# A change to a kernel

A Trainium2 kernel in Tile. Each change is traced through the code before it is run; then its result is given, and at the end why.

## The inputs

From the reference program:

~~~python
kernel_name = 'mk_flamingo_gated_d4_seqx_r8_c030b7'
~~~

The reference program's inputs, by name, type and shape:

~~~text
x: float32 [4, 256, 256]
ctx_512: float32 [4, 256, 64]
g_xattn: float32 [4]
g_ffn: float32 [4]
L0_xattn_W_k: float32 [64, 64]
L0_xattn_b_k: float32 [64]
L0_xattn_ln_gamma: float32 [256]
L0_xattn_ln_beta: float32 [256]
L0_ffn_gate_w: float32 [256, 8]
L0_ffn_gate_b: float32 [8]
L0_ffn_expert_w: float32 [8, 256, 256]
L0_ffn_expert_b: float32 [8, 256]
L1_xattn_Wq: float32 [256, 256]
L1_xattn_Wkv_expand: float32 [512, 64]
L1_xattn_Wout: float32 [256, 256]
L1_ffn_w_gate: float32 [1024, 256]
L1_ffn_w_up: float32 [1024, 256]
L1_ffn_w_down: float32 [256, 1024]
L2_xattn_Wq: float32 [64, 64]
L2_xattn_Wk: float32 [64, 64]
L2_xattn_gamma_raw: float32 []
L2_ffn_w12: float32 [8, 256, 256]
L2_ffn_w3: float32 [8, 256, 128]
L2_ffn_router_w: float32 [8, 256]
L2_ffn_expert_bias: float32 [8]
L2_ffn_sw1: float32 [1024, 256]
L2_ffn_sw2: float32 [1024, 256]
L2_ffn_sw3: float32 [256, 1024]
L3_ffn_W_router: float32 [8, 256]
L3_ffn_W_sgate: float32 [1, 256]
L3_ffn_Ws_gate_up: float32 [256, 1408]
L3_ffn_Ws_down: float32 [704, 256]
L3_ffn_We_gate_up: float32 [8, 256, 352]
L3_ffn_We_down: float32 [8, 176, 256]
~~~

## The kernel

This version passes the check below. Parts that the changes do not touch are left out, as marked.

~~~python
from contextlib import ExitStack, contextmanager
import numpy as np
import concourse.bass as bass
import concourse.tile as tile
from concourse import mybir
from concourse._compat import with_exitstack
from concourse.masks import make_identity
F32 = mybir.dt.float32
BF16 = mybir.dt.bfloat16
U32 = mybir.dt.uint32
AF = mybir.ActivationFunctionType
ALU = mybir.AluOpType
AX = mybir.AxisListType
PSUM = bass.MemoryType.PSUM
P = 128
B, S, D, C = 4, 256, 256, 64
NT = B * S // P
HT = NT // 2
TH = HT * P
KC = D // P
E = 8
H1, D1 = 16, 16
# ... lines 23 to 25 left out
TOPK2 = int(S * 0.3)
SH2, RT2 = 1024, 128
SH3, RT3 = 704, 176
RH3 = RT3 // 2
ROUND = 12582912.0
NEG = -1.0e30
LOWEST = -3.0e38
# ... lines 33 to 35 left out
CW_Q2 = CW_V1 + H1 * (D1 + 1)
CW_K2 = CW_Q2 + C
CW_END = CW_K2 + C
CHUNKS2S = [P] * (SH2 // P)
CHUNKS2R = [RT2] * E
CHUNKS3S = [min(P, SH3 - c) for c in range(0, SH3, P)]
CHUNKS3R = [RH3] * (2 * E)
@with_exitstack
def flamingo(ctx: ExitStack, tc: tile.TileContext, a: dict, out: bass.AP):
    nc = tc.nc
    const = ctx.enter_context(tc.tile_pool(name="const", bufs=1))
    wpool = ctx.enter_context(tc.tile_pool(name="wpool", bufs=13))
    xtp = ctx.enter_context(tc.tile_pool(name="xtp", bufs=2))
    xnp = ctx.enter_context(tc.tile_pool(name="xnp", bufs=6))
    tmp = ctx.enter_context(tc.tile_pool(name="tmp", bufs=4))
    small = ctx.enter_context(tc.tile_pool(name="small", bufs=4))
    pools = {}
    @contextmanager
    def psum(stage, singles, doubles):
        with ExitStack() as both:
            for n, bufs in ((1, singles), (2, doubles)):
                if bufs:
                    pools[n] = both.enter_context(
                        tc.tile_pool(name=f"ps{n}_{stage}", bufs=bufs, space=PSUM, reuse_waits="tile")
                    )
            yield
    def bank(dtype=F32):
        return pools[1].tile([P, 512 if dtype == F32 else 1024], dtype, tag="b1", name="b1")
    def banks():
        return pools[2].tile([P, 2, 512], F32, tag="b2", name="b2")
    stage = ctx.enter_context(ExitStack())
    stage.enter_context(psum("l0", 4, 2))
    def sm(shape, name, dtype=F32):
        return small.tile([P, *shape], dtype, tag=name, name=name)
    def t512(name):
        return tmp.tile([P, 512], F32, tag="t512", name=name)
    turn = [0]
    def evac(dst, src):
        turn[0] ^= 1
        if turn[0]:
            nc.vector.tensor_copy(dst, src)
        else:
            nc.scalar.copy(dst, src)
    def weights(src, width):
        w = wpool.tile([P, 1024], F32, tag="w", name="w")
        nc.sync.dma_start(w[:, :width], src)
        return w
    x = []
    xv = a["x"].rearrange("b (t p) d -> (b t) p d", p=P)
    for t in range(NT):
        xt = const.tile([P, D], F32, tag=f"x{t}", name=f"x{t}")
        nc.sync.dma_start(xt, xv[t])
        x.append(xt)
    ctxA = const.tile([C + 1, B * S], F32, tag="ctxA", name="ctxA")
    nc.sync.dma_start(ctxA, a["ctxA"])
    cw = const.tile([C + 1, CW_END], F32, tag="cw", name="cw")
    nc.sync.dma_start(cw, a["cw"])
    gates = const.tile([P, 2, 4], F32, tag="gates", name="gates")
    nc.sync.dma_start(gates[:, 0, :], a["g_xattn"].partition_broadcast(P))
    nc.sync.dma_start(gates[:, 1, :], a["g_ffn"].partition_broadcast(P))
    rows = const.tile([P, 2, D], F32, tag="rows", name="rows")
    nc.sync.dma_start(rows[:, 0, :], a["ln_gamma"].partition_broadcast(P))
    nc.sync.dma_start(rows[:, 1, :], a["ln_beta"].partition_broadcast(P))
    router = const.tile([P, KC, 3 * E + 1], F32, tag="router", name="router")
    nc.sync.dma_start(router, a["router"])
    rbias = const.tile([P, 2, E], F32, tag="rbias", name="rbias")
    nc.sync.dma_start(rbias[:, 0, :], a["gate_b"].partition_broadcast(P))
    nc.sync.dma_start(rbias[:, 1, :], a["expert_bias"].partition_broadcast(P))
    gam = const.tile([P, 1], F32, tag="gam", name="gam")
    nc.sync.dma_start(gam, a["gamma_raw"].partition_broadcast(P))
    had = const.tile([P, P], F32, tag="had", name="had")
    nc.sync.dma_start(had, a["hadamard"])
    ident = const.tile([P, P], F32, tag="ident", name="ident")
    make_identity(nc, ident)
    identb = const.tile([P, P], BF16, tag="identb", name="identb")
    nc.vector.tensor_copy(identb, ident)
    ones = const.tile([P, P], F32, tag="ones", name="ones")
    nc.gpsimd.memset(ones, 1.0)
    neghalf = const.tile([P, HT], F32, tag="neghalf", name="neghalf")
    nc.gpsimd.memset(neghalf, -0.5)
    iota = const.tile([P, E], F32, tag="iota", name="iota")
    nc.gpsimd.iota(iota, [[1, E]], base=0, channel_multiplier=0, allow_small_or_imprecise_dtypes=True)
    cmask = const.tile([P, 2, 3, P], BF16, tag="cmask", name="cmask")
    nc.gpsimd.memset(cmask, 0.0)
    for side, sign in ((0, -1), (1, 1)):
        for blk in (0, 2):
            nc.gpsimd.affine_select(
                out=cmask[:, side, blk, :], in_=cmask[:, side, blk, :], pattern=[[sign, P]],
                compare_op=ALU.is_ge, fill=NEG, base=0, channel_multiplier=-sign,
            )
    nc.scalar.activation(gates, gates, AF.Tanh)
    def gate(kind, layer):
        return gates[:, kind, layer : layer + 1]
    def layernorm(h):
        mv = sm([HT, 2], "ln_mv")
        for i in range(HT):
            st = sm([6], "ln_st")
            nc.vector.bn_stats(st, x[h * HT + i])
            nc.vector.bn_aggr(mv[:, i, :], st)
        ve = sm([HT], "ln_ve")
        nc.vector.tensor_scalar_add(ve, mv[:, :, 1], 1e-5)
        rstd = sm([HT], "ln_rstd")
        nc.gpsimd.tensor_tensor(rstd, ve, neghalf, ALU.pow)
        tiles = []
        for i in range(HT):
            xn = xnp.tile([P, D], F32, tag="xn", name="xn")
            nc.vector.tensor_scalar(
                xn, x[h * HT + i], mv[:, i, 0:1], rstd[:, i : i + 1], ALU.subtract, ALU.mult
            )
            tiles.append(xn)
        return tiles
    def transposed(tiles):
        xt = xtp.tile([P, KC, TH], F32, tag="xnT", name="xnT")
        for kc in range(KC):
            pt = bank()
            for i, xn in enumerate(tiles):
                nc.tensor.transpose(pt[:, i * P : (i + 1) * P], xn[:, kc * P : (kc + 1) * P], ident)
            evac(xt[:, kc, :], pt)
        return xt
    def project(dst, lhs, rhs):
        for kc in range(KC):
            nc.tensor.matmul(dst, lhs(kc), rhs(kc), start=kc == 0, stop=kc == KC - 1)
    def route(xt, c0, n):
        pl = bank()[:, : HT * n].rearrange("p (t e) -> p t e", e=n)
        for i in range(HT):
            project(
                pl[:, i, :], lambda kc: xt[:, kc, i * P : (i + 1) * P], lambda kc: router[:, kc, c0 : c0 + n]
            )
        return pl
    def top2(vals):
        m8 = sm([HT, E], "top_m8")
        i8 = sm([HT, E], "top_i8", U32)
        for i in range(HT):
            nc.vector.max(out=m8[:, i, :], in_=vals[:, i, :])
            nc.vector.max_index(out=i8[:, i, :], in_max=m8[:, i, :], in_values=vals[:, i, :])
        at = sm([HT, 2], "top_at")
        nc.vector.tensor_copy(at, i8[:, :, 0:2])
        mask = sm([HT, E], "top_mask")
        other = sm([HT, E], "top_other")
        io = iota.unsqueeze(1).to_broadcast([P, HT, E])
        nc.vector.tensor_tensor(mask, io, at[:, :, 0:1].to_broadcast([P, HT, E]), ALU.is_equal)
        nc.vector.tensor_tensor(other, io, at[:, :, 1:2].to_broadcast([P, HT, E]), ALU.is_equal)
        nc.vector.tensor_add(mask, mask, other)
        return mask
    def add_scaled(t, val, scale):
        nc.vector.scalar_tensor_tensor(x[t], val, scale, x[t], ALU.mult, ALU.add)
    def swiglu(dst, w, hs, xt):
        pg = banks()
        for side in range(2):
            project(
                pg[:hs, side, :],
                lambda kc: w[:, (side * KC + kc) * hs : (side * KC + kc + 1) * hs],
                lambda kc: xt[:, kc, :],
            )
        sil = t512("sil")
        nc.scalar.activation(sil[:hs, :], pg[:hs, 0, :], AF.Silu)
        nc.vector.tensor_mul(dst, pg[:hs, 1, :], sil[:hs, :])
    def swiglu_ffn(pool, xts, name, shared, routed, per_expert, shared_scale, combine):
        ws = [(weights(a[name + "_s"][j, :, : 4 * hs + D], 4 * hs + D), hs) for j, hs in enumerate(shared)]
        for h in range(2):
            hT = pool.tile([P, len(shared), TH], F32, tag="hT", name="hT")
            for j, (w, hs) in enumerate(ws):
                swiglu(hT[:hs, j, :], w, hs, xts[h])
            for i in range(HT):
                po = bank()[:, :D]
                for j, (w, hs) in enumerate(ws):
                    nc.tensor.matmul(
                        po, hT[:hs, j, i * P : (i + 1) * P], w[:hs, 4 * hs : 4 * hs + D],
                        start=j == 0, stop=j == len(ws) - 1,
                    )
                add_scaled(h * HT + i, po, shared_scale(h, i))
        for e in range(E):
            js = range(e * per_expert, (e + 1) * per_expert)
            ws = [(weights(a[name + "_r"][j, :, : 4 * routed[j] + D], 4 * routed[j] + D), routed[j]) for j in js]
            for h in range(2):
                he = pool.tile([P, per_expert, TH], F32, tag="he", name="he", bufs=3)
                for j, (w, hs) in enumerate(ws):
                    swiglu(he[:hs, j, :], w, hs, xts[h])
                for i in range(HT):
                    po = bank()[:, :D]
                    for j, (w, hs) in enumerate(ws):
                        nc.tensor.matmul(
                            po, he[:hs, j, i * P : (i + 1) * P], w[:hs, 4 * hs : 4 * hs + D],
                            start=j == 0, stop=j == len(ws) - 1,
                        )
                    add_scaled(h * HT + i, po, combine(h, i, e))
    with tc.tile_pool(name="l0a", bufs=1) as lp:
        kvT = lp.tile([C, B * S], F32, tag="kvT", name="kvT")
        for h in range(2):
            pk = bank()
            nc.tensor.matmul(
                pk[:C, :], cw[:, CW_KV0 : CW_KV0 + C], ctxA[:, h * TH : (h + 1) * TH], start=True, stop=True
            )
            evac(kvT[:, h * TH : (h + 1) * TH], pk[:C, :])
        kvn = lp.tile([P, NT, C], F32, tag="kvn", name="kvn")
        pk = bank()
        for t in range(NT):
            nc.tensor.matmul(
                pk[:, t * C : (t + 1) * C], ctxA[:, t * P : (t + 1) * P], cw[:, CW_KV0 : CW_KV0 + C],
                start=True, stop=True,
            )
        evac(kvn.rearrange("p t c -> p (t c)"), pk)
        for h in range(2):
            xt = transposed(layernorm(h))
            sim = lp.tile([P, HT, S], F32, tag="sim", name="sim", bufs=2)
            mv = sm([HT, 2], "s0_mv")
            for b in range(2):
                bb = 2 * h + b
                po = bank()
                for jc in range(2):
                    nc.tensor.matmul(
                        po[:C, :S], kvn[:, 2 * bb + jc, :], xt[:, jc, b * S : (b + 1) * S],
                        start=jc == 0, stop=jc == 1,
                    )
                oT = t512("oT0")[:C, :S]
                evac(oT, po[:C, :S])
                for it in range(2):
                    i = 2 * b + it
                    ps = bank()[:, :S]
                    nc.tensor.matmul(
                        ps, oT[:, it * P : (it + 1) * P], kvT[:, bb * S : (bb + 1) * S], start=True, stop=True
                    )
                    st = sm([6], "ln_st")
# ... lines 259 to 284 left out
    graph = const.tile([P, NT, S], F32, tag="graph", name="graph")
    def graph_rows(pool, qkT2, t, rows_of):
# ... lines 287 to 291 left out
        sim = pool.tile([P, S], F32, tag="g_sim", name="g_sim")
        sig = pool.tile([P, S], F32, tag="g_sig", name="g_sig")
        nc.vector.tensor_copy(sim, ps)
        nc.scalar.activation(sig, ps, AF.Sigmoid, scale=1.0 / 16.0)
        left = sim
        for k in range(0, TOPK2, 8):
            m8 = sm([8], "g_m8")
            nc.vector.max(out=m8, in_=left)
            if k + 8 < TOPK2:
                work = pool.tile([P, S], F32, tag="g_work", name="g_work")
# ... lines 302 to 307 left out
    def graph_batch(b, al):
        for it in range(2):
            pt = bank()[:, :S]
            for jt in range(2):
                nc.tensor.transpose(pt[:, jt * P : (jt + 1) * P], al[:, jt, it * P : (it + 1) * P], ident)
            nc.vector.tensor_add(graph[:, 2 * b + it, :], al[:, it, :], pt)
    with tc.tile_pool(name="l0f", bufs=2) as lp:
        eb = lp.tile([P, E * D], F32, tag="eb", name="eb", bufs=1)
        nc.sync.dma_start(eb, a["expert_b"].partition_broadcast(P))
        qkT2 = lp.tile([C, 2, B * S], F32, tag="qkT2", name="qkT2", bufs=1)
        for side, c0 in enumerate((CW_Q2, CW_K2)):
# ... lines 319 to 322 left out
        ws = [weights(a["expert_w"][j], KC * 2 * D) for j in range(E // 2)]
        for h in range(2):
# ... lines 325 to 330 left out
            for i in range(HT):
                t = h * HT + i
                re = lp.tile([P, E, D], F32, tag="re", name="re")
# ... lines 334 to 348 left out
                if t % 2 == 0:
                    al = lp.tile([P, 2, S], F32, tag="al", name="al")
# ... lines 351 to 353 left out
    with tc.tile_pool(name="l1", bufs=1) as l1:
        wq1 = [l1.tile([P, 2 * FF1], BF16, tag=f"wq1_{n}", name=f"wq1_{n}") for n in range(3)]
        mw = l1.tile([P, 3], F32, tag="mw", name="mw")
        rmw = l1.tile([P, 3], F32, tag="rmw", name="rmw")
# ... lines 358 to 381 left out
        with tc.tile_pool(name="l1a", bufs=2) as lp, psum("l1a", 8, 0):
            wq = weights(a["l1_wq"], KC * 4 * P)
            wo = weights(a["l1_wo"], KC * D)
            kT = lp.tile([P, 4, B * S], F32, tag="kT1", name="kT1", bufs=1)
# ... lines 386 to 394 left out
            va = lp.tile([P, NT, H1, 32], F32, tag="va1", name="va1", bufs=1)
# ... lines 396 to 403 left out
            for n in range(2):
                cm = lp.tile([P, 2, 4, 4, 32], F32, tag=f"cm1_{n}", name=f"cm1_{n}", bufs=1)
                nc.gpsimd.memset(cm, 0.0)
                cms.append(cm)
            ternary()
            def group(n):
                return slice(32 * n, 32 * (n + 1))
            def masked(side):
                pn = [bank() for _ in range(4)]
                for n in range(4):
                    nc.tensor.matmul(
                        pn[n][:, : 3 * P].rearrange("p (a k) -> p a k", a=3)[:, 0::2, :], identb,
                        cmask[:, side, 0::2, :], start=True, stop=False,
                    )
                return pn
            def maxima(b):
                tok = slice((b % 2) * S, (b % 2 + 1) * S)
                qT = lp.tile([P, 4, S], F32, tag="qT1", name="qT1")
# ... lines 422 to 427 left out
                m3 = lp.tile([P, 4, 4, 3], F32, tag="m31", name="m31")
# ... lines 429 to 459 left out
            def attended(b, qT):
                att = [lp.tile([P, H1, D1], F32, tag=f"att1_{qt}", name=f"att1_{qt}") for qt in range(2)]
                for j in range(4):
# ... lines 463 to 473 left out
                    pT = lp.tile([P, 4, 3 * P], F32, tag="pT1", name="pT1", bufs=3)
# ... lines 475 to 491 left out
                    oT = lp.tile([P, 2, S], F32, tag="oT1", name="oT1")
# ... lines 493 to 506 left out
                for qt in range(2):
# ... lines 508 to 511 left out
                    attT = lp.tile([P, D], F32, tag="attT1", name="attT1")
# ... lines 513 to 530 left out
        with tc.tile_pool(name="l1f", bufs=2) as lp:
            gdn = l1.tile([P, 1], F32, tag="gdn", name="gdn")
            nc.vector.tensor_scalar(gdn, mw[:, 2:3], gate(1, 1), 1.0 / 128.0, ALU.mult, ALU.mult)
            def rounded(dst, src, scale, work):
                nc.vector.tensor_scalar(work, src, scale, ROUND, ALU.mult, ALU.add)
                nc.vector.tensor_scalar(dst, work, ROUND, 127.0, ALU.subtract, ALU.min)
            for h in range(2):
# ... lines 538 to 551 left out
                for i in range(HT):
                    q = lp.tile([P, D], BF16, tag="xq", name="xq", bufs=4)
# ... lines 554 to 560 left out
                xqT = lp.tile([P, KC, TH], BF16, tag="xqT", name="xqT")
# ... lines 562 to 566 left out
                z = lp.tile([P, FF1 // P, TH], F32, tag="z", name="z", bufs=3)
# ... lines 568 to 579 left out
                for s in (1, 2, 4):
                    zn = lp.tile([P, FF1 // P, TH], F32, tag="z", name="z", bufs=3)
# ... lines 582 to 588 left out
                for i in range(HT):
# ... lines 590 to 601 left out
                    work = lp.tile([P, FF1], F32, tag="hwork", name="hwork")
                    hq = lp.tile([P, FF1], BF16, tag="hq", name="hq")
                    rounded(hq, pf.rearrange("p a c -> p (a c)"), hs, work)
                    pt = bank(BF16)
                    for c in range(FF1 // P):
                        nc.tensor.transpose(pt[:, c * P : (c + 1) * P], hq[:, c * P : (c + 1) * P], identb)
                    hqT = lp.tile([P, FF1], BF16, tag="hqT", name="hqT")
                    evac(hqT, pt)
                    po = bank()[:, :D]
                    for c in range(FF1 // P):
                        nc.tensor.matmul(
                            po, hqT[:, c * P : (c + 1) * P], wq1[2][:, c * D : (c + 1) * D],
                            start=c == 0, stop=c == FF1 // P - 1,
                        )
                    coef = sm([1], "q_coef")
                    nc.vector.tensor_mul(coef, hm, gdn)
                    add_scaled(h * HT + i, po, coef)
    nc.scalar.activation(gam, gam, AF.Sigmoid)
    cg = const.tile([P, 2], F32, tag="cg", name="cg")
    nc.vector.tensor_scalar(cg[:, 1:2], gam, gate(0, 2), 0.5, ALU.mult, ALU.mult)
    nc.vector.tensor_scalar(cg[:, 0:1], gam, -1.0, 1.0, ALU.mult, ALU.add)
    nc.vector.tensor_mul(cg[:, 0:1], cg[:, 0:1], gate(0, 2))
    for h in range(2):
        for i, xn in enumerate(layernorm(h)):
            t = h * HT + i
            add_scaled(t, xn, cg[:, 0:1])
            add_scaled(t, graph[:, t, :], cg[:, 1:2])
    with tc.tile_pool(name="l2f", bufs=2) as lp:
        xts, combine = [], []
        for h in range(2):
            xts.append(transposed(layernorm(h)))
            sc = sm([HT, E], "r_sc")
            nc.scalar.activation(sc, route(xts[h], E, E), AF.Sigmoid)
            sel = sm([HT, E], "r_lg")
            nc.vector.tensor_add(sel, sc, rbias[:, 1:2, :].to_broadcast([P, HT, E]))
            cwt = sm([HT, E], "r_cw")
            nc.vector.tensor_mul(cwt, top2(sel), sc)
            den = sm([HT], "r_den")
            nc.vector.tensor_reduce(den, cwt, AX.X, ALU.add)
            nc.vector.tensor_scalar_add(den, den, 1e-9)
            nc.vector.reciprocal(den, den)
            nc.vector.tensor_scalar_mul(den, den, gate(1, 2))
            nc.vector.tensor_mul(cwt, cwt, den.unsqueeze(2).to_broadcast([P, HT, E]))
            combine.append(cwt)
        swiglu_ffn(
            lp, xts, "ffn2", CHUNKS2S, CHUNKS2R, 1,
            lambda h, i: gate(1, 2), lambda h, i, e: combine[h][:, i, e : e + 1],
        )
    stage.close()
    with tc.tile_pool(name="l3a", bufs=2) as lp, psum("l3a", 8, 0):
        kT = lp.tile([P, 2, B * S], F32, tag="kT3", name="kT3", bufs=1)
        nc.sync.dma_start(kT, a["l3_kT"])
        va = lp.tile([P, NT, KV3, 32], F32, tag="va3", name="va3", bufs=1)
        nc.sync.dma_start(va, a["l3_v"])
        pads = []
        for n in range(4):
            pad = lp.tile([P, 2, G3, 4, 32], F32, tag=f"pad3_{n}", name=f"pad3_{n}", bufs=1)
            nc.gpsimd.memset(pad, 0.0)
            pads.append(pad)
        def queries(qT, ah, qt, pad):
            pt = bank()
            for g in range(G3):
                nc.tensor.transpose(
                    pt[:, g * P : (g + 1) * P], pad[:, ah, g].rearrange("p k c -> p (k c)"), ident
                )
            evac(qT[:, ah, :, qt * P : (qt + 1) * P], pt.rearrange("p (g q) -> p g q", g=G3))
        def group(k):
            return slice(32 * k, 32 * (k + 1))
        class Maxima:
            def __init__(self, b):
                self.b = b
                self.units = [(ah, qt, g0) for ah in range(2) for qt in range(2) for g0 in (0, 2)]
                self.qT = lp.tile([P, 2, G3, S], F32, tag="qT3", name="qT3")
                self.qm = lp.tile([P, 2, G3, S], F32, tag="qm3", name="qm3")
                self.pads = pads[2 * (b % 2) : 2 * (b % 2) + 2]
                for qt, pad in enumerate(self.pads):
                    if b > 1:
                        nc.gpsimd.memset(pad[:, :, :, :, D3], 0.0)
                    for ah in range(2):
                        src = tiles[2 * (b % 2) + qt].rearrange("p (a k g d) -> p a g k d", a=2, k=4, g=G3)
                        nc.gpsimd.tensor_copy(pad[:, ah, :, :, :D3], src[:, ah])
                    for ah in range(2):
                        queries(self.qT, ah, qt, pad)
            def score(self, u, k, pn, half):
                ah, qt, g0 = self.units[u]
                nc.tensor.matmul(
                    pn[:, half * S : (half + 1) * S], self.qT[group(k), ah, g0 + half, qt * P : (qt + 1) * P],
                    kT[group(k), ah, self.b * S : (self.b + 1) * S], start=True, stop=True,
                )
            def reduce(self, u, k, pn):
                ah, qt, g0 = self.units[u]
                nc.vector.tensor_reduce(
                    self.pads[qt][:, ah, g0 : g0 + 2, k, D3], pn.rearrange("p (g s) -> p g s", g=2),
                    AX.X, ALU.max, negate=True,
                )
            def finish(self, u):
                ah, qt, g0 = self.units[u]
                if g0:
                    queries(self.qm, ah, qt, self.pads[qt])
        class Sums:
            def __init__(self, b, qm):
                self.b, self.qm = b, qm
                self.units = [(ah, g0, kt) for ah in range(2) for g0 in (0, 2) for kt in range(2)]
                self.att = [lp.tile([P, H3, D3], F32, tag=f"att3_{qt}", name=f"att3_{qt}") for qt in range(2)]
                self.pT = {}
            def score(self, u, k, pn):
                ah, g0, kt = self.units[u]
                c = self.b * S + kt * P
                nc.tensor.matmul(
                    pn, kT[group(k), ah, c : c + P], self.qm[group(k), ah, g0 : g0 + 2, :], start=True, stop=True
                )
            def reduce(self, u, k, pn):
                if u not in self.pT:
                    self.pT[u] = lp.tile([P, 4, 2 * S], F32, tag="pT3", name="pT3", bufs=3)
                nc.scalar.activation(self.pT[u][:, k, :], pn, AF.Exp, scale=D3**-0.5)
            def finish(self, u):
# ... lines 718 to 728 left out
                oT = lp.tile([P, 2, S], F32, tag="oT3", name="oT3")
# ... lines 730 to 739 left out
                for qt in range(2):
                    to = self.att[qt].rearrange("p (a k g) d -> p a k g d", a=2, k=4)[:, ah, :, g0 : g0 + 2, :]
                    nc.vector.tensor_mul(to, ov[:, qt, :, :, :D3], rec[:, qt].to_broadcast([P, 4, 2, D3]))
                if u == len(self.units) - 1:
                    for qt in range(2):
                        xt = x[2 * self.b + qt]
                        nc.gpsimd.tensor_add(xt, xt, self.att[qt].rearrange("p h d -> p (h d)"))
        def matmul_set(m, mk, s, sk, u):
            ms, ss = {k: bank() for k in mk}, {k: bank() for k in sk}
            for k in mk:
                m.score(u, k, ms[k], 0)
            for k in sk:
                s.score(u, k, ss[k])
            for k in mk:
                m.score(u, k, ms[k], 1)
            for k in mk:
                m.reduce(u, k, ms[k])
            for k in sk:
                s.reduce(u, k, ss[k])
        sums = None
        for b in range(B + 1):
            if b < B and b % 2 == 0:
                tiles = layernorm(b // 2)
            mx = Maxima(b) if b < B else None
            for u in range(8):
                if mx is None or sums is None:
                    matmul_set(mx, range(4) if mx else (), sums, range(4) if sums else (), u)
                    if sums and u:
# ... lines 768 to 774 left out
                    mx.finish(u)
            if sums:
                sums.finish(7)
            sums = Sums(b, mx.qm) if mx else None
    stage.enter_context(psum("l3f", 4, 2))
    with tc.tile_pool(name="l3f", bufs=2) as lp:
        xts, combine, sgate = [], [], []
        for h in range(2):
            xts.append(transposed(layernorm(h)))
            pl = route(xts[h], 2 * E, E + 1)
            nmax = sm([HT], "r_max")
            nc.vector.tensor_reduce(nmax, pl[:, :, :E], AX.X, ALU.max, negate=True)
            pr = sm([HT, E], "r_lg")
            nc.vector.tensor_tensor(pr, pl[:, :, :E], nmax.unsqueeze(2).to_broadcast([P, HT, E]), ALU.add)
            sg = sm([HT], "r_sg")
            nc.scalar.activation(sg, pl[:, :, E], AF.Sigmoid)
            nc.vector.tensor_scalar_mul(sg, sg, gate(1, 3))
            nc.scalar.activation(pr, pr, AF.Exp)
            den = sm([HT], "r_den")
            nc.vector.tensor_reduce(den, pr, AX.X, ALU.add)
            nc.vector.reciprocal(den, den)
            nc.vector.tensor_mul(pr, pr, den.unsqueeze(2).to_broadcast([P, HT, E]))
            cwt = sm([HT, E], "r_cw")
            nc.vector.tensor_mul(cwt, top2(pr), pr)
            nc.vector.tensor_scalar_mul(cwt, cwt, gate(1, 3))
            combine.append(cwt)
            sgate.append(sg)
        swiglu_ffn(
            lp, xts, "ffn3", CHUNKS3S, CHUNKS3R, 2,
            lambda h, i: sgate[h][:, i : i + 1], lambda h, i, e: combine[h][:, i, e : e + 1],
        )
    for t in range(NT):
        nc.sync.dma_start(out[t // 2, (t % 2) * P : (t % 2 + 1) * P, :], x[t])
def _kc(w):
    n = w.shape[1]
    return w.reshape(KC, P, n).transpose(1, 0, 2).reshape(P, KC * n)
def _chunks(up_gate, down, sizes):
    gate, up = up_gate
    out = np.zeros((len(sizes), P, 4 * max(sizes) + D), np.float32)
    c = 0
    for j, hs in enumerate(sizes):
        out[j, :, : 2 * hs] = _kc(gate[:, c : c + hs])
        out[j, :, 2 * hs : 4 * hs] = _kc(up[:, c : c + hs])
        out[j, :hs, 4 * hs : 4 * hs + D] = down[c : c + hs]
        c += hs
    return out
def _layout(i):
    ctx = i["ctx_512"].reshape(B * S, C)
    one = np.ones((1, B * S), np.float32)
    cw = np.zeros((C + 1, CW_END), np.float32)
    cw[:C, CW_KV0 : CW_KV0 + C] = i["L0_xattn_W_k"].T
    cw[C, CW_KV0 : CW_KV0 + C] = i["L0_xattn_b_k"]
    wkv, wq = i["L1_xattn_Wkv_expand"], i["L1_xattn_Wq"]
    wq1 = np.zeros((D, 4 * P), np.float32)
    for h in range(H1):
        rows = slice(h * D1, (h + 1) * D1)
        k0 = 32 * h
        cw[:C, CW_K1 + k0 : CW_K1 + k0 + D1] = wkv[rows].T
        cw[C, CW_K1 + k0 + D1] = 1.0
        v0 = CW_V1 + h * (D1 + 1)
        cw[:C, v0 : v0 + D1] = wkv[D + h * D1 : D + (h + 1) * D1].T
        cw[C, v0 + D1] = 1.0
        wq1[:, k0 : k0 + D1] = wq[rows].T
    cw[:C, CW_Q2 : CW_Q2 + C] = i["L2_xattn_Wq"].T
    cw[:C, CW_K2 : CW_K2 + C] = i["L2_xattn_Wk"].T
    router = np.concatenate(
        [i["L0_ffn_gate_w"], i["L2_ffn_router_w"].T, i["L3_ffn_W_router"].T, i["L3_ffn_W_sgate"].T], axis=1
    )
    had = np.ones((1, 1), np.float32)
    while had.shape[0] < P:
        had = np.block([[had, had], [had, -had]])
    kT = np.zeros((2, 4, 32, B * S), np.float32)
    kT[:, :, :D3] = ctx.T.reshape(2, 4, D3, B * S)
    kT[:, :, D3] = 1.0
    va = np.zeros((B * S, KV3, 32), np.float32)
    va[:, :, :D3] = ctx.reshape(B * S, KV3, D3)
    va[:, :, D3] = 1.0
    w12, w3 = i["L2_ffn_w12"], i["L2_ffn_w3"]
    gu, dn = i["L3_ffn_We_gate_up"], i["L3_ffn_We_down"]
    sgu = i["L3_ffn_Ws_gate_up"]
    ew = i["L0_ffn_expert_w"].reshape(E // 2, 2, KC, P, D).transpose(0, 3, 2, 1, 4)
    a = {
        "x": i["x"],
        "ctxA": np.concatenate([ctx.T, one]),
        "cw": cw,
        "g_xattn": i["g_xattn"],
        "g_ffn": i["g_ffn"],
        "ln_gamma": i["L0_xattn_ln_gamma"],
        "ln_beta": i["L0_xattn_ln_beta"],
        "router": router.reshape(KC, P, -1).transpose(1, 0, 2),
        "gate_b": i["L0_ffn_gate_b"],
        "expert_bias": i["L2_ffn_expert_bias"],
        "gamma_raw": i["L2_xattn_gamma_raw"].reshape(1),
        "hadamard": had,
        "expert_w": ew.reshape(E // 2, P, KC * 2 * D),
        "expert_b": i["L0_ffn_expert_b"].reshape(E * D),
        "l1_wq": _kc(wq1),
        "l1_wo": _kc(i["L1_xattn_Wout"].T),
        "l1_w0": i["L1_ffn_w_gate"].T.reshape(KC, P, FF1),
        "l1_w1": i["L1_ffn_w_up"].T.reshape(KC, P, FF1),
        "l1_w2": i["L1_ffn_w_down"].T.reshape(2, 4, P, D).transpose(0, 2, 1, 3).reshape(2, P, FF1),
        "l3_kT": kT.reshape(2, P, B * S).transpose(1, 0, 2),
        "l3_v": va.reshape(NT, P, KV3, 32).transpose(1, 0, 2, 3),
        "ffn2_s": _chunks((i["L2_ffn_sw1"].T, i["L2_ffn_sw2"].T), i["L2_ffn_sw3"].T, CHUNKS2S),
        "ffn2_r": np.concatenate(
            [_chunks((w12[e, :RT2].T, w12[e, RT2:].T), w3[e].T, [RT2]) for e in range(E)]
        ),
        "ffn3_s": _chunks((sgu[:, :SH3], sgu[:, SH3:]), i["L3_ffn_Ws_down"], CHUNKS3S),
        "ffn3_r": np.concatenate(
            [_chunks((gu[e, :, :RT3], gu[e, :, RT3:]), dn[e], [RH3] * 2) for e in range(E)]
        ),
    }
    return {n: np.ascontiguousarray(v) for n, v in a.items()}
def kernel(**inputs):
    import concourse.bacc as bacc
    from concourse.bass_utils import run_bass_kernel_spmd
    arrays = _layout({n: np.asarray(v) for n, v in inputs.items()})
    nc = bacc.Bacc("TRN2", target_bir_lowering=False, num_devices=1)
    args = {
        n: nc.dram_tensor(f"in_{n}_dram", v.shape, mybir.dt.from_np(v.dtype), kind="ExternalInput").ap()
        for n, v in arrays.items()
    }
    out = nc.dram_tensor("out_dram", (B, S, D), F32, kind="ExternalOutput").ap()
    with tile.TileContext(nc) as tc:
        flamingo(tc, args, out)
    r = run_bass_kernel_spmd(nc, [{f"in_{n}_dram": v for n, v in arrays.items()}], core_ids=[0])
    return r.results[0]["out_dram"]
~~~

## The check

Each version is built for the chip and then run in the instruction-level simulator with its race detector on. The run must end, and the outputs must be finite and agree with the reference within bounds. A version can fail by a data race, a semaphore race, a deadlock, NaN or inf, wrong values, a read of memory that it has not written, or a refusal by the build. The simulator fills memory that was never written with NaN and refuses most reads of bytes that still belong to an earlier tile. Tile gives a tile its slot at its first write; tiles of one tag take their slots in the order in which the code first writes them, while other ready work may be reordered; a deadlock over slots is found when the kernel is built. The race detector takes semaphore waits and drains, with what follows from them, as order. Queue order serves between TensorE's matmuls and transposes, except in the row-tile case below; on another engine it does not order a compute instruction's write after an earlier compute instruction's read, whatever the distance. It also counts as data races, when nothing orders them, two engines on one PSUM bank and 32-partition quadrant, reads included; two matmuls from different row tiles of one tiling mode into one bank and quadrant; and two Pool instructions in which different Q7 cores both read or both write the same 16 partitions, the cores being counted from each operand's start partition. A wait on an engine's compute instruction covers its earlier compute instructions. Most reads of SBUF or PSUM bytes last written under another tensor's name are refused, padding included.

## Change 1, to the kernel above

~~~diff
--- before.py
+++ after.py
@@ -39,14 +39,15 @@
 CHUNKS2S = [P] * (SH2 // P)
 CHUNKS2R = [RT2] * E
 CHUNKS3S = [min(P, SH3 - c) for c in range(0, SH3, P)]
-CHUNKS3R = [RH3] * (2 * E)
+NB = (2 * B * S + E * (P - 1)) // P
+W3R = KC * 2 * RT3 + 2 * D
 @with_exitstack
 def flamingo(ctx: ExitStack, tc: tile.TileContext, a: dict, out: bass.AP):
     nc = tc.nc
     const = ctx.enter_context(tc.tile_pool(name="const", bufs=1))
-    wpool = ctx.enter_context(tc.tile_pool(name="wpool", bufs=13))
+    wpool = ctx.enter_context(tc.tile_pool(name="wpool", bufs=11))
     xtp = ctx.enter_context(tc.tile_pool(name="xtp", bufs=2))
-    xnp = ctx.enter_context(tc.tile_pool(name="xnp", bufs=6))
+    xnp = ctx.enter_context(tc.tile_pool(name="xnp", bufs=10))
     tmp = ctx.enter_context(tc.tile_pool(name="tmp", bufs=4))
     small = ctx.enter_context(tc.tile_pool(name="small", bufs=4))
     pools = {}
@@ -124,6 +125,29 @@
                 compare_op=ALU.is_ge, fill=NEG, base=0, channel_multiplier=-sign,
             )
     nc.scalar.activation(gates, gates, AF.Tanh)
+    rows_in = tc.dram_tile([NB * P, D], F32, name="rows_in")
+    rows_out = tc.dram_tile([NB * P, D], F32, name="rows_out")
+    zero = const.tile([P, D], F32, tag="zero", name="zero")
+    nc.gpsimd.memset(zero, 0.0)
+    nc.sync.dma_start(
+        rows_in.rearrange("(n p) d -> p n d", p=P), zero.unsqueeze(1).to_broadcast([P, NB, D])
+    )
+    onesb = const.tile([P, P], BF16, tag="onesb", name="onesb")
+    nc.gpsimd.memset(onesb, 1.0)
+    before = const.tile([P, P], BF16, tag="before", name="before")
+    nc.gpsimd.affine_select(
+        out=before, in_=onesb, pattern=[[1, P]], compare_op=ALU.is_ge, fill=0.0, base=-1, channel_multiplier=-1
+    )
+    lower = const.tile([P, E, E], F32, tag="lower", name="lower")
+    nc.gpsimd.memset(lower, 1.0)
+    nc.gpsimd.affine_select(
+        out=lower, in_=lower, pattern=[[1, E], [-1, E]], compare_op=ALU.is_ge, fill=0.0, base=-1,
+        channel_multiplier=0,
+    )
+    block = const.tile([P, NB], F32, tag="block", name="block")
+    nc.gpsimd.iota(block, [[1, NB]], base=0, channel_multiplier=0, allow_small_or_imprecise_dtypes=True)
+    part = const.tile([P, 1], F32, tag="part", name="part")
+    nc.gpsimd.iota(part, [[1, 1]], base=0, channel_multiplier=1, allow_small_or_imprecise_dtypes=True)
     def gate(kind, layer):
         return gates[:, kind, layer : layer + 1]
     def layernorm(h):
@@ -162,7 +186,7 @@
                 pl[:, i, :], lambda kc: xt[:, kc, i * P : (i + 1) * P], lambda kc: router[:, kc, c0 : c0 + n]
             )
         return pl
-    def top2(vals):
+    def top2(vals, hot=None):
         m8 = sm([HT, E], "top_m8")
         i8 = sm([HT, E], "top_i8", U32)
         for i in range(HT):
@@ -170,13 +194,97 @@
             nc.vector.max_index(out=i8[:, i, :], in_max=m8[:, i, :], in_values=vals[:, i, :])
         at = sm([HT, 2], "top_at")
         nc.vector.tensor_copy(at, i8[:, :, 0:2])
+        if hot is None:
+            hot = sm([2, HT, E], "top_hot")
+        io = iota.unsqueeze(1).to_broadcast([P, HT, E])
+        for n in range(2):
+            nc.vector.tensor_tensor(hot[:, n], io, at[:, :, n : n + 1].to_broadcast([P, HT, E]), ALU.is_equal)
         mask = sm([HT, E], "top_mask")
-        other = sm([HT, E], "top_other")
-        io = iota.unsqueeze(1).to_broadcast([P, HT, E])
-        nc.vector.tensor_tensor(mask, io, at[:, :, 0:1].to_broadcast([P, HT, E]), ALU.is_equal)
-        nc.vector.tensor_tensor(other, io, at[:, :, 1:2].to_broadcast([P, HT, E]), ALU.is_equal)
-        nc.vector.tensor_add(mask, mask, other)
+        nc.vector.tensor_add(mask, hot[:, 0], hot[:, 1])
         return mask
+    class Dispatch:
+        def __init__(self, name, pool, hot, combine):
+            self.name, self.pool = name, pool
+            mask = self.sm([NT + 1, E], "d_mask", BF16)
+            nc.gpsimd.memset(mask[:, NT, :], 0.0)
+            nc.vector.tensor_add(mask[:, :NT, :], hot[:, 0], hot[:, 1])
+            pr = bank()[:, : (NT + 1) * E].rearrange("p (t e) -> p t e", e=E)
+            for t in (NT, *range(NT)):
+                r = (t + 1) % (NT + 1)
+                nc.tensor.matmul(
+                    pr[:, r:, :], onesb, mask[:, t : t + 1, :].to_broadcast([P, NT + 1 - r, E]),
+                    start=t == NT, stop=False, skip_group_check=True,
+                )
+            nc.tensor.matmul(pr, before, mask, start=False, stop=True, skip_group_check=True)
+            nb = self.sm([E], "d_nb")
+            nc.vector.tensor_scalar(nb, pr[:, NT, :], 1.0 / P, 0.5 - 0.5 / P, ALU.mult, ALU.add)
+            nc.vector.tensor_scalar_add(nb, nb, ROUND)
+            nc.vector.tensor_scalar(nb, nb, ROUND, None, ALU.subtract)
+            before_e = self.sm([E, E], "d_before")
+            nc.vector.tensor_mul(before_e, lower, nb.unsqueeze(1).to_broadcast([P, E, E]))
+            first = self.sm([E], "d_first")
+            nc.vector.tensor_reduce(first, before_e, AX.X, ALU.add)
+            end = self.sm([E], "d_end")
+            nc.vector.tensor_add(end, first, nb)
+            nc.vector.tensor_scalar_mul(first, first, float(P))
+            place = self.sm([NT, E], "d_place")
+            nc.vector.tensor_tensor(place, pr[:, :NT, :], first.unsqueeze(1).to_broadcast([P, NT, E]), ALU.add)
+            pick = self.sm([2, NT, E], "d_pick")
+            nc.vector.tensor_mul(pick, hot, place.unsqueeze(1).to_broadcast([P, 2, NT, E]))
+            at = self.sm([2, NT], "d_at")
+            nc.vector.tensor_reduce(at, pick, AX.X, ALU.add)
+            self.at = self.sm([2, NT], "d_row", U32)
+            nc.vector.tensor_copy(self.at, at)
+            ended = self.sm([NB, E], "d_ended")
+            nc.vector.tensor_tensor(
+                ended, block.unsqueeze(2).to_broadcast([P, NB, E]), end.unsqueeze(1).to_broadcast([P, NB, E]),
+                ALU.is_ge,
+            )
+            of = self.sm([NB], "d_expert")
+            nc.vector.tensor_reduce(of, ended, AX.X, ALU.add)
+            nc.vector.tensor_scalar(of, of, float(E - 1), float(P), ALU.min, ALU.mult)
+            self.of = self.sm([NB], "d_of", U32)
+            nc.vector.tensor_scalar(self.of, of, part, None, ALU.add)
+            nc.vector.tensor_mul(pick, hot, combine.unsqueeze(1).to_broadcast([P, 2, NT, E]))
+            self.coef = self.sm([2, NT], "d_coef")
+            nc.vector.tensor_reduce(self.coef, pick, AX.X, ALU.add)
+        def sm(self, shape, name, dtype=F32):
+            return self.pool.tile([P, *shape], dtype, tag=name, name=name, bufs=1)
+        def indices(self, ap):
+            return bass.IndirectOffsetOnAxis(ap=ap, axis=0)
+        def send(self, tiles):
+            for t, xn in enumerate(tiles):
+                for n in range(2):
+                    sent = nc.gpsimd.indirect_dma_start(
+                        out=rows_in, out_offset=self.indices(self.at[:, n, t : t + 1]), in_=xn, in_offset=None
+                    )
+                    if t + n:
+                        tc.declare_no_dep(sent.ins, group=self.name, reason="all pairs have rows of their own")
+                    tc.add_to_no_dep_group(self.name, sent.ins)
+        def blocks(self, src, width):
+            for n in range(NB):
+                w = self.pool.tile([P, width], F32, tag="d_w", name="d_w", bufs=4)
+                nc.gpsimd.indirect_dma_start(
+                    out=w, out_offset=None, in_=src, in_offset=self.indices(self.of[:, n : n + 1])
+                )
+                xb = self.pool.tile([P, D], F32, tag="d_x", name="d_x", bufs=6)
+                nc.sync.dma_start(xb, rows_in[n * P : (n + 1) * P, :])
+                pt = bank()[:, :D]
+                for kc in range(KC):
+                    nc.tensor.transpose(pt[:, kc * P : (kc + 1) * P], xb[:, kc * P : (kc + 1) * P], ident)
+                xbT = self.pool.tile([P, KC, P], F32, tag="d_xT", name="d_xT", bufs=3)
+                evac(xbT.rearrange("p k t -> p (k t)"), pt)
+                yield n, xbT, w
+        def receive(self, n, y):
+            nc.sync.dma_start(rows_out[n * P : (n + 1) * P, :], y)
+        def collect(self):
+            for t in range(NT):
+                for n in range(2):
+                    y = self.pool.tile([P, D], F32, tag="d_yt", name="d_yt", bufs=8)
+                    nc.gpsimd.indirect_dma_start(
+                        out=y, out_offset=None, in_=rows_out, in_offset=self.indices(self.at[:, n, t : t + 1])
+                    )
+                    add_scaled(t, y, self.coef[:, n, t : t + 1])
     def add_scaled(t, val, scale):
         nc.vector.scalar_tensor_tensor(x[t], val, scale, x[t], ALU.mult, ALU.add)
     def swiglu(dst, w, hs, xt):
@@ -190,34 +298,31 @@
         sil = t512("sil")
         nc.scalar.activation(sil[:hs, :], pg[:hs, 0, :], AF.Silu)
         nc.vector.tensor_mul(dst, pg[:hs, 1, :], sil[:hs, :])
-    def swiglu_ffn(pool, xts, name, shared, routed, per_expert, shared_scale, combine):
-        ws = [(weights(a[name + "_s"][j, :, : 4 * hs + D], 4 * hs + D), hs) for j, hs in enumerate(shared)]
-        for h in range(2):
-            hT = pool.tile([P, len(shared), TH], F32, tag="hT", name="hT")
+    def shared_weights(name, sizes):
+        return [(weights(a[name + "_s"][j, :, : 4 * hs + D], 4 * hs + D), hs) for j, hs in enumerate(sizes)]
+    def shared_ffn(pool, ws, h, xt, scale):
+        hT = pool.tile([P, len(ws), TH], F32, tag="hT", name="hT")
+        for j, (w, hs) in enumerate(ws):
+            swiglu(hT[:hs, j, :], w, hs, xt)
+        for i in range(HT):
+            po = bank()[:, :D]
             for j, (w, hs) in enumerate(ws):
-                swiglu(hT[:hs, j, :], w, hs, xts[h])
-            for i in range(HT):
-                po = bank()[:, :D]
-                for j, (w, hs) in enumerate(ws):
-                    nc.tensor.matmul(
-                        po, hT[:hs, j, i * P : (i + 1) * P], w[:hs, 4 * hs : 4 * hs + D],
-                        start=j == 0, stop=j == len(ws) - 1,
-                    )
-                add_scaled(h * HT + i, po, shared_scale(h, i))
+                nc.tensor.matmul(
+                    po, hT[:hs, j, i * P : (i + 1) * P], w[:hs, 4 * hs : 4 * hs + D],
+                    start=j == 0, stop=j == len(ws) - 1,
+                )
+            add_scaled(h * HT + i, po, scale(i))
+    def routed_ffn(pool, xts, name, routed, combine):
         for e in range(E):
-            js = range(e * per_expert, (e + 1) * per_expert)
-            ws = [(weights(a[name + "_r"][j, :, : 4 * routed[j] + D], 4 * routed[j] + D), routed[j]) for j in js]
+            w, hs = weights(a[name + "_r"][e, :, : 4 * routed + D], 4 * routed + D), routed
             for h in range(2):
-                he = pool.tile([P, per_expert, TH], F32, tag="he", name="he", bufs=3)
-                for j, (w, hs) in enumerate(ws):
-                    swiglu(he[:hs, j, :], w, hs, xts[h])
+                he = pool.tile([P, TH], F32, tag="he", name="he", bufs=3)
+                swiglu(he[:hs, :], w, hs, xts[h])
                 for i in range(HT):
                     po = bank()[:, :D]
-                    for j, (w, hs) in enumerate(ws):
-                        nc.tensor.matmul(
-                            po, he[:hs, j, i * P : (i + 1) * P], w[:hs, 4 * hs : 4 * hs + D],
-                            start=j == 0, stop=j == len(ws) - 1,
-                        )
+                    nc.tensor.matmul(
+                        po, he[:hs, i * P : (i + 1) * P], w[:hs, 4 * hs : 4 * hs + D], start=True, stop=True
+                    )
                     add_scaled(h * HT + i, po, combine(h, i, e))
     with tc.tile_pool(name="l0a", bufs=1) as lp:
         kvT = lp.tile([C, B * S], F32, tag="kvT", name="kvT")
@@ -643,10 +748,10 @@
             nc.vector.tensor_scalar_mul(den, den, gate(1, 2))
             nc.vector.tensor_mul(cwt, cwt, den.unsqueeze(2).to_broadcast([P, HT, E]))
             combine.append(cwt)
-        swiglu_ffn(
-            lp, xts, "ffn2", CHUNKS2S, CHUNKS2R, 1,
-            lambda h, i: gate(1, 2), lambda h, i, e: combine[h][:, i, e : e + 1],
-        )
+        ws = shared_weights("ffn2", CHUNKS2S)
+        for h in range(2):
+            shared_ffn(lp, ws, h, xts[h], lambda i: gate(1, 2))
+        routed_ffn(lp, xts, "ffn2", RT2, lambda h, i, e: combine[h][:, i, e : e + 1])
     stage.close()
     with tc.tile_pool(name="l3a", bufs=2) as lp, psum("l3a", 8, 0):
         kT = lp.tile([P, 2, B * S], F32, tag="kT3", name="kT3", bufs=1)
@@ -778,9 +883,15 @@
             sums = Sums(b, mx.qm) if mx else None
     stage.enter_context(psum("l3f", 4, 2))
     with tc.tile_pool(name="l3f", bufs=2) as lp:
-        xts, combine, sgate = [], [], []
+        ws = shared_weights("ffn3", CHUNKS3S)
+        xns, xts, sgate = [], [], []
+        hot = lp.tile([P, 2, NT, E], F32, tag="hot", name="hot", bufs=1)
+        combine = lp.tile([P, NT, E], F32, tag="combine", name="combine", bufs=1)
         for h in range(2):
-            xts.append(transposed(layernorm(h)))
+            half = slice(h * HT, (h + 1) * HT)
+            tiles = layernorm(h)
+            xns += tiles
+            xts.append(transposed(tiles))
             pl = route(xts[h], 2 * E, E + 1)
             nmax = sm([HT], "r_max")
             nc.vector.tensor_reduce(nmax, pl[:, :, :E], AX.X, ALU.max, negate=True)
@@ -794,15 +905,32 @@
             nc.vector.tensor_reduce(den, pr, AX.X, ALU.add)
             nc.vector.reciprocal(den, den)
             nc.vector.tensor_mul(pr, pr, den.unsqueeze(2).to_broadcast([P, HT, E]))
-            cwt = sm([HT, E], "r_cw")
-            nc.vector.tensor_mul(cwt, top2(pr), pr)
-            nc.vector.tensor_scalar_mul(cwt, cwt, gate(1, 3))
-            combine.append(cwt)
+            top2(pr, hot[:, :, half])
+            nc.vector.tensor_scalar_mul(combine[:, half], pr, gate(1, 3))
             sgate.append(sg)
-        swiglu_ffn(
-            lp, xts, "ffn3", CHUNKS3S, CHUNKS3R, 2,
-            lambda h, i: sgate[h][:, i : i + 1], lambda h, i, e: combine[h][:, i, e : e + 1],
-        )
+        disp = Dispatch("ffn3", lp, hot, combine)
+        disp.send(xns)
+        shared_ffn(lp, ws, 0, xts[0], lambda i: sgate[0][:, i : i + 1])
+        for n, xbT, w in disp.blocks(a["ffn3_r"], W3R):
+            pg = bank()[:, : 2 * RT3]
+            project(pg, lambda kc: xbT[:, kc, :], lambda kc: w[:, kc * 2 * RT3 : (kc + 1) * 2 * RT3])
+            hb = lp.tile([P, RT3], F32, tag="hb", name="hb")
+            nc.scalar.activation(hb, pg[:, :RT3], AF.Silu)
+            nc.vector.tensor_mul(hb, hb, pg[:, RT3:])
+            pt = bank()[:, : 2 * P]
+            for c in range(2):
+                nc.tensor.transpose(pt[:RH3, c * P : (c + 1) * P], hb[:, c * RH3 : (c + 1) * RH3], ident)
+            hbT = lp.tile([P, 2, P], F32, tag="hbT", name="hbT")
+            evac(hbT[:RH3].rearrange("p c t -> p (c t)"), pt[:RH3, :])
+            po = bank()[:, :D]
+            for c in range(2):
+                c0 = KC * 2 * RT3 + c * D
+                nc.tensor.matmul(po, hbT[:RH3, c, :], w[:RH3, c0 : c0 + D], start=c == 0, stop=c == 1)
+            y = lp.tile([P, D], F32, tag="yb", name="yb", bufs=3)
+            evac(y, po)
+            disp.receive(n, y)
+        shared_ffn(lp, ws, 1, xts[1], lambda i: sgate[1][:, i : i + 1])
+        disp.collect()
     for t in range(NT):
         nc.sync.dma_start(out[t // 2, (t % 2) * P : (t % 2 + 1) * P, :], x[t])
 def _kc(w):
@@ -818,6 +946,12 @@
         out[j, :hs, 4 * hs : 4 * hs + D] = down[c : c + hs]
         c += hs
     return out
+def _blocks(up, down):
+    n = up.shape[2]
+    out = np.zeros((E, P, KC * n + down.shape[1] * D), np.float32)
+    out[:, :, : KC * n] = up.reshape(E, KC, P, n).transpose(0, 2, 1, 3).reshape(E, P, KC * n)
+    out[:, : down.shape[2], KC * n :] = down.transpose(0, 2, 1, 3).reshape(E, down.shape[2], -1)
+    return out.reshape(E * P, -1)
 def _layout(i):
     ctx = i["ctx_512"].reshape(B * S, C)
     one = np.ones((1, B * S), np.float32)
@@ -880,9 +1014,7 @@
             [_chunks((w12[e, :RT2].T, w12[e, RT2:].T), w3[e].T, [RT2]) for e in range(E)]
         ),
         "ffn3_s": _chunks((sgu[:, :SH3], sgu[:, SH3:]), i["L3_ffn_Ws_down"], CHUNKS3S),
-        "ffn3_r": np.concatenate(
-            [_chunks((gu[e, :, :RT3], gu[e, :, RT3:]), dn[e], [RH3] * 2) for e in range(E)]
-        ),
+        "ffn3_r": _blocks(gu, dn.reshape(E, 2, RH3, D)),
     }
     return {n: np.ascontiguousarray(v) for n, v in a.items()}
 def kernel(**inputs):
~~~

### Trace

1. Hunks in order.
   - Constants: `NB`, `W3R`. `wpool` goes from 13 to 11 slots, `xnp` from 6 to 10.
   - Setup: DRAM tiles `rows_in` and `rows_out`, a zeroing DMA, and constants `onesb`, `before`, `lower`, `block`, `part`.
   - `top2`: one-hots go into `hot`, either given or tag `top_hot`.
   - `Dispatch`: matmul prefix count in one `b1` bank, row indices, block-to-expert map, scatter, gathers.
   - `swiglu_ffn` is split into `shared_ffn` and `routed_ffn`. Layer 2 uses both.
   - Layer 3 sends token rows to blocks, runs 23 blocks, and collects.
   - Host: `_blocks` builds `ffn3_r` as [1024, 1216].

2. Is `NB` large enough? (2048 + 8·127)//128 = 3064//128 = 23. The sum of ceil(c_e/128) with total 2048 is at most floor(3064/128) = 23. Rows run 0 to 2943, so no index leaves the [2944, 256] tiles.

3. Prefix matmuls. `for t in (NT, *range(NT))`, `r = (t + 1) % (NT + 1)`.
   - t=8: r=0, start=True, writes 9·8 = 72 columns with ones times `mask[:, 8]`, which the Pool memset zeroed. Every column's bit becomes set and its value 0.
   - t=0: r=1, width 8 groups. t=3: r=4, width 5. t=7: r=8, width 1. Group t thus holds the counts of tiles below t, and group 8 holds the total.
   - `before[p, j]` keeps 1 where j - p - 1 >= 0, so its matmul adds the earlier partitions of the same tile.
   - Only one `first_mm` hits this bank and later ones add where bits are set, as the Trainium skill's PSUM page says. All operands are bf16 zeros and ones, hence exact, and all span 128 rows, so row tiles do not differ.

4. Block counts. `nb` = round(c/128 + 0.5 - 1/256). c=0 gives 0.496, so 0. c=1 gives 0.5039, so 1. c=128 gives 1.496, so 1. c=129 gives 2. `ROUND` is added and subtracted in separate instructions on fp32 tiles, so rounding happens. The ceiling is right.

5. Offsets. `lower` has pattern `[[1, E], [-1, E]]`, base -1: e - e' - 1 >= 0, so e' < e. Reducing the last axis gives `first[e]`. `end` is taken before `first` is multiplied by 128, in the written order. `place` = within-expert rank + 128·first. `at` picks one entry through the one-hot. Two picks of a token are distinct experts, so all 2048 rows are distinct. The copy to U32 is of whole numbers below 2^24.

6. Expert of a block. `ended[n, e]` = n >= end[e]; its sum is the number of finished experts, which names the owner. An expert with no tokens has end equal to its predecessor's and is skipped. Unused trailing blocks give 8, cut by `ALU.min` to 7. Then ·128 + partition is at most 1023, inside [1024, 1216]. `part` is a [P, 1] fp32 pointer scalar, legal on the Vector engine.

7. Are the rows read from `rows_in` all written? The early DMA maps `(n p) d -> p n d` over all 23 blocks from `zero`, a source with repeats, which is allowed. The destination names each element once. Padding rows are therefore finite zeros.

8. Order of the DRAM writes. `sent` number 0 has no `declare_no_dep`; the others give up order inside group "ffn3" only. Is overlap of these 16 scatters real? Step 5 shows distinct rows, so no bytes collide. Does the zero DMA stay ordered? It is not in the group, so each scatter keeps its edge to it. The `xb` load reads a slice of `rows_in` and must wait for all 16 scatters. None of its pairs is declared free, since the load never joins the group. How the builder's access history keeps 16 unordered writers is not visible; the printed lines give no reason for loss.

9. `rows_out`: 23 stores on sync each cover their own 128 rows, and each gather in `collect` names the whole tile, so it follows all stores. All 2944 rows are written before any gather. `shared_ffn(1)` between them updates `x` and does not touch `rows_out`.

10. Block body, shapes. `pg` is 352 columns of a 512-column bank. `w` row layout: 704 for two kc parts of 352, then 2·256. `W3R` = 704 + 512 = 1216. `_blocks`: up reshaped (8, 2, 128, 352), matching partition = row within kc. Down (8, 2, 88, 256) becomes rows [88, 512], matching `c0 = 704 + c*256`. `gu` holds gate then up, and `pg[:, :176]` feeds Silu. Right.

11. `hb` halves of 88 columns are transposed into `pt[:88]`, and `evac` reads only `[:RH3]`. The down matmul reads `hbT[:88]` and `w[:88]`. No unwritten bytes. The two transposes write disjoint columns and do not accumulate. `tensor_mul(hb, hb, pg...)` has one PSUM input. Silu reads `pg` on ScalarE, and the Vector read of the same bank needs Silu's `hb`, so they are ordered.

12. Engines on `pr`: matmuls write; `nb` and `place` both read on Vector. The Pool memset touches only SBUF `mask`. Both DRAM directions of the indirect DMA are issued from gpsimd, where they belong. Neighbouring Pool instructions in setup all start at partition 0, so cores keep their own partitions.

13. Slots. `xnp`: eight `xn` tiles live until `send`, ten slots. Could the second `layernorm` block? Earlier tiles from l3a are released by reads that precede this point. `xnT`: both halves live, two slots, no third request. `wpool`: 8 shared tiles in layer 2 plus one routed is 9 of 11; layer 3 holds 6, and routed weights no longer use the pool. `r_sg`: 2 of 4. `d_w` 4, `d_x` 6 and `yb` 3 are each consumed in the order written. `d_yt`: 8 slots for 16 gathers, each freed by its `add_scaled`. Lines in `ternary` are partly left out; they used the old 13 slots, and how many are live at once cannot be counted fully, though the l1 arrays w0, w1, w2 in two pieces each plus `wq` and `wo` come to 8.

14. Space. All stages: wpool -8192, xnp +4096, new constants about 1.7 KiB, `top_hot` against `top_other` +512, so the net is negative. Stage l3f grows: hT 24576, d_w 19456, d_x 6144, d_xT 3072, d_yt 8192, hb, hbT and yb about 6.5 KiB, small tags under 5 KiB, about 73 KiB. With wpool 44, constants near 32, xnT 8, xn 10, t512 8 and small tiles, this comes near 180 KiB, well under 208.

15. `top2` with `hot[:, :, half]`: [P, 2, 4, 8], `hot[:, n]` is [P, 4, 8], matching. Both halves fill all of `hot` and `combine` before `Dispatch`. `mask` there goes unread, harmless. `combine` = softmax·gate, and `coef` selects it by one-hot: the same sum as before, in another order. PSUM for l3f: 4 + 2·2 = 8 banks, unchanged.

16. Weighing. No certain fault was found: counts, indices, layout, space and slots close. The riskiest access is the group of 16 unordered scatters into `rows_in` followed by the block loads. It closes by distinct rows from `place` and by the group naming only the scatters; what remains is the builder's handling of such a group, where a lost edge would be a data race. The forecast is a pass.

Verdict before the run: it passes the check (chance of passing: 77 in 100).

### Result

The version passed the check. It also gave the right result on a Trainium2 chip.

## Why change 1 passed

A near version deadlocked:

~~~text
DeadlockException: Deadlock detected!
Tile d_of_5745 (needed by I-5746, InstTensorScalarPtr from kernel.py::246) is waiting for a slot of tag 'd_of' (without tag= or offset=, a tile's tag is its name) of pool 'l3f' (bufs=1); all of that tag's slots are held by d_of_5742.
Tile d_x_6079 (needed by I-6080, InstDMACopy from kernel.py::270) is waiting for a slot of tag 'd_x' (without tag= or offset=, a tile's tag is its name) of pool 'l3f' (bufs=6); all of that tag's slots are held by d_x_5911, d_x_5939, d_x_5967, d_x_5995, d_x_6023, d_x_6051.
If the tiles on a line above must be live at the same time, raise bufs= for their tag or give some of them another tag.
[cut]
~~~

From that version to this one:

~~~diff
--- before.py
+++ after.py
@@ -210,10 +210,11 @@
             nc.vector.tensor_add(mask[:, :NT, :], hot[:, 0], hot[:, 1])
             pr = bank()[:, : (NT + 1) * E].rearrange("p (t e) -> p t e", e=E)
-            nc.tensor.matmul(pr, before, mask, start=True, stop=False)
-            for t in range(NT):
+            for t in (NT, *range(NT)):
+                r = (t + 1) % (NT + 1)
                 nc.tensor.matmul(
-                    pr[:, t + 1 :, :], onesb, mask[:, t : t + 1, :].to_broadcast([P, NT - t, E]),
-                    start=False, stop=t == NT - 1, skip_group_check=True,
+                    pr[:, r:, :], onesb, mask[:, t : t + 1, :].to_broadcast([P, NT + 1 - r, E]),
+                    start=t == NT, stop=False, skip_group_check=True,
                 )
+            nc.tensor.matmul(pr, before, mask, start=False, stop=True, skip_group_check=True)
             nb = self.sm([E], "d_nb")
             nc.vector.tensor_scalar(nb, pr[:, NT, :], 1.0 / P, 0.5 - 0.5 / P, ALU.mult, ALU.add)
@@ -240,5 +241,5 @@
                 ALU.is_ge,
             )
-            of = self.sm([NB], "d_of")
+            of = self.sm([NB], "d_expert")
             nc.vector.tensor_reduce(of, ended, AX.X, ALU.add)
             nc.vector.tensor_scalar(of, of, float(E - 1), float(P), ALU.min, ALU.mult)
~~~

Inside `Dispatch.sm` every tag has `bufs=1`, so two tiles that must live together need different tags. `self.of` is computed from `of`: `nc.vector.tensor_scalar(self.of, of, part, None, ALU.add)`. The destination takes its slot at that first write, while `of` is still being read by the same instruction. The pair can exist only because the source has its own tag: `of = self.sm([NB], "d_expert")` beside `self.of = self.sm([NB], "d_of", U32)`. The different dtype does not separate them; the tag does.

The near version used "d_of" for both. Its message names exactly this: d_of_5745, needed by I-5746, an InstTensorScalarPtr, waits while d_of_5742 holds the only slot. The holder cannot be released before its reader runs, and that reader is the waiting instruction. The deciding rule comes from the code's `bufs=1` and the message.

The d_x line is likely a consequence. The gathers into `w` index with `self.of`, so the projections cannot run, and the six `d_x` slots follow. The neighbouring pair is safe in the same way: `at` uses "d_at" and `self.at` uses "d_row".

The trace in hindsight. The forecast was right, but the trace never checked the tags inside `Dispatch.sm`. Step 13 counted `d_w`, `d_x`, `yb` and `d_yt` and passed over the `bufs=1` tags, where the near version deadlocked.

Step 14 is false at "new constants about 1.7 KiB": 1024+256+256+256+92+4 = 1888 bytes, 1.84 KiB. It is also false at "about 73 KiB": 24576+19456+6144+3072+8192+6528+3144 = 71112 bytes, 69.4 KiB. The net stays negative and the space conclusion stands.

Step 13's count of 8 weight tiles in layer 1 rested on left-out lines; the pass settles that 11 slots build. The pass also settles step 8's doubt about the scatter group, under the race detector.

To carry over. When a change adds a helper that allocates with `bufs=1` and a tag taken from a name, list every tag it is given and check that no instruction reads one tile of a tag while first writing another of the same tag.
